# A change to a kernel

A Trainium2 kernel in raw Bass. Each change is traced through the code before it is run; then its result is given, and at the end why.

## The kernel

This version passes the check below. Parts that the changes do not touch are left out, as marked.

~~~python
from contextlib import ExitStack
import numpy as np
import concourse.bass as bass
from concourse import mybir
P = 128
F32 = mybir.dt.float32
BF16 = mybir.dt.bfloat16
ALU = mybir.AluOpType
ACT = mybir.ActivationFunctionType
AX = mybir.AxisListType
ds = bass.ds
BANK = 512
# ... lines 13 to 24 left out
def adaln_mamba_moe(nc, t, out, dbg=None):
    B, T, C = t["x"].shape
    KC = C // P
# ... lines 28 to 31 left out
    TAPS = t["conv_w"].shape[1]
    NT = T // P
    NTA = B * NT
    CH = T // BANK
    NE = t["smha_sim"].shape[1]
    HD = t["qkv"].shape[3]
    IM = t["w1"].shape[2]
    KI = IM // P
    QKV = 3 * HD
    SCALE = float(HD) ** -0.5
    TPC = BANK // P
# ... lines 43 to 45 left out
    with ExitStack() as whole:
        in_use = []
        def sem(name):
            in_use.append(nc.alloc_semaphore(name=name))
            return in_use[-1]
# ... lines 51 to 54 left out
        def sb(ctx, name, shape, dt=F32):
            return ctx.enter_context(nc.sbuf_tensor(name, shape, dt))
        def psum(ctx, name, shape, dt=F32):
            return ctx.enter_context(nc.psum_tensor(name, shape, dt))
# ... lines 59 to 64 left out
        ident = sb(whole, "ident", [P, P])
        a_neg = sb(whole, "a_neg", [P, ND, NS])
        simn = sb(whole, "simn", [P, 2, KC, NE])
# ... lines 68 to 70 left out
        st = sb(whole, "st", [P, NTA * 6])
        mean = sb(whole, "mean", [P, NTA])
        rstd = sb(whole, "rstd", [P, NTA])
        ssq = sb(whole, "ssq", [P, NTA])
        rnorm = sb(whole, "rnorm", [P, NTA])
        SA, CA, GA, SB, CB, GB = range(6)
        def tile(buf, i, width=C):
            return buf[:, ds(i * width, width)]
        def variance(then, std, diff, lo, hi):
            _, mean0, cv0, _, mean1, cv1 = (st[:].rearrange("p (t s) -> p s t", s=6)[:, v, lo:hi] for v in range(6))
            then(nc.vector.tensor_tensor(diff[:, lo:hi], mean0, mean1, ALU.subtract))
            then(nc.vector.tensor_tensor(mean[:, lo:hi], mean0, mean1, ALU.add))
            then(nc.vector.tensor_tensor(std[:, lo:hi], cv0, cv1, ALU.add))
            then(nc.vector.scalar_tensor_tensor(out=diff[:, lo:hi], in0=diff[:, lo:hi], scalar=0.25,
                                                in1=diff[:, lo:hi], op0=ALU.mult, op1=ALU.mult))
            then(nc.vector.tensor_scalar_mul(mean[:, lo:hi], mean[:, lo:hi], 0.5))
            then(nc.vector.tensor_scalar(std[:, lo:hi], std[:, lo:hi], 1.0 / C, EPS_LN, ALU.mult, ALU.add))
# ... lines 88 to 98 left out
            std = sb(ph, "std", [P, NTA])
            diff = sb(ph, "diff", [P, NTA])
# ... lines 101 to 188 left out
                def then(ins):
                    step[0] += 1
                    ins.then_inc(u_dve, 1)
                    dve.wait_ge(u_dve, step[0])
# ... lines 193 to 209 left out
        def gate_buffers(ctx, tag, n):
            shapes = {"lg": [P, n, NE], "l2": [P, n, NE], "mask": [P, n, NE], "one": [P, n, NE], "key": [P, n, NE],
                      "rank": [P, NE], "red": [P, 6, n]}
            return {name: sb(ctx, f"{tag}_{name}", shape) for name, shape in shapes.items()}
# ... lines 214 to 241 left out
        def gate_weights(then, which, lo, n, gb):
            l2, mask, red = gb["l2"], gb["mask"], gb["red"]
            out_w = rw[:, which, lo * NE:(lo + n) * NE].rearrange("p (t e) -> p t e", e=NE)
            then(nc.vector.tensor_tensor(l2[:], l2[:], mask[:], ALU.mult))
            then(nc.vector.tensor_reduce(red[:, 3, :], l2[:], AX.X, ALU.add))
            then(nc.vector.reciprocal(red[:, 4, :], red[:, 3, :]))
            then(nc.vector.tensor_tensor(out_w, l2[:], red[:, 4, :].unsqueeze(2).to_broadcast([P, n, NE]), ALU.mult))
        for b in range(B):
            lo = b * NT
            with ExitStack() as seq:
# ... lines 252 to 260 left out
                with ExitStack() as ph:
# ... lines 262 to 272 left out
                    NBR = 2 * TPC
# ... lines 274 to 315 left out
                    def _(pe):
# ... lines 317 to 369 left out
                        def turn_du(v):
# ... lines 371 to 376 left out
                            for j in range(TPC):
                                at = c * BANK + j * P
# ... lines 379 to 420 left out
                    def _(act):
                        def squares(c):
                            for p in range(TPC):
                                i = c * TPC + p
                                act.wait_ge(s_h, i + 1)
                                if i:
                                    act.wait_ge(s_sqn, i)
                                nc.scalar.activation(junk[:], h[c % HR][:, p * C:(p + 1) * C], ACT.Square,
                                                     accum_out=ssq[:, lo + i:lo + i + 1]).then_inc(s_sqn, 1)
# ... lines 430 to 440 left out
                        def keep_in(c):
                            for m in range(ND):
                                at = c * ND + m
# ... lines 444 to 541 left out
                    def _(dve):
                        step = [0]
                        def then(ins):
                            step[0] += 1
                            ins.then_inc(s_v, 1)
                            dve.wait_ge(s_v, step[0])
# ... lines 548 to 579 left out
                        def convolve(c):
                            for pair in range(0, ND, 2):
                                for k in range(TAPS):
                                    for j in range(2):
                                        m, at = pair + j, (c * ND + pair) * TAPS + 2 * k + j
# ... lines 585 to 649 left out
                with ExitStack() as ph:
# ... lines 651 to 666 left out
                    s_cb = [sem(f"z{b}_cb{r}") for r in range(2)]
# ... lines 668 to 778 left out
                    def _(dve):
# ... lines 780 to 782 left out
                        def step(c, n, q):
# ... lines 784 to 797 left out
                with ExitStack() as ph:
# ... lines 799 to 805 left out
                    if b == 0:
                        gsign = sb(ph, "gsign", [P, B, C])
                        gmag = sb(ph, "gmag", [P, B, C])
                        std = sb(ph, "std1", [P, NTA])
                        diff = sb(ph, "diff1", [P, NTA])
# ... lines 811 to 813 left out
                    s_wz, s_wo, s_z, s_zs, s_yt, s_yd, s_yg, s_o, s_x, s_cen, s_h, s_og, s_r, s_v, s_bn, s_var, s_std = (
# ... lines 815 to 828 left out
                    def _(pe):
                        def gate_and_turn(c):
                            for m in range(ND):
# ... lines 832 to 839 left out
                                at = c * ND + m
# ... lines 841 to 875 left out
                    def _(dve):
# ... lines 877 to 922 left out
                        step = [0]
                        def then(ins):
                            step[0] += 1
                            ins.then_inc(s_v, 1)
                            dve.wait_ge(s_v, step[0])
# ... lines 928 to 959 left out
                        if b == 0:
                            dve.wait_ge(s_std, 1)
                            then(nc.vector.reciprocal(rstd[:, NT:NTA], std[:, NT:NTA]))
            retire_semaphores()
        with ExitStack() as ffn:
# ... lines 965 to 984 stand in the diff
                    pst = [psum(pro, f"q_pst{p}", [P, 2, P]) for p in range(2)]
                    psn = psum(pro, "n1_psn", [P, BANK])
                    psl = psum(pro, "n1_psl", [P, BANK])
                    (s_wq, s_vec, s_bn, s_d, s_ve, s_sd, s_c, s_h, s_cn, s_nb, s_sq, s_tr, s_cp, s_lg, s_ga, s_gx,
                     s_rank, s_q, s_comb, s_t, s_a) = (sem("f_" + n) for n in (
                         "wq", "vec", "bn", "d", "ve", "sd", "c", "h", "cn", "nb", "sq", "tr", "cp", "lg", "ga", "gx",
# ... lines 991 to 1004 left out
                    def _(pool):
                        for e in range(NE):
                            nc.gpsimd.memset(gb["rank"][:, e:e + 1], float(NE - e)).then_inc(s_rank, 1)
                    @block.tensor
                    def _(pe):
                        def turn(i):
                            pe.wait_ge(s_nb, i + 1)
                            if 0 < i - GT or 2 <= i < GT:
                                pe.wait_ge(s_cp, i if i > GT else i - 1)
                            for k in range(KC):
                                last = nc.tensor.transpose(turned(i)[:, k * P:(k + 1) * P], nb[i % GT][:, k * P:(k + 1) * P],
                                                           ident[:])
                            last.then_inc(s_tr, 1)
# ... lines 1018 to 1024 stand in the diff
                            pe.wait_ge(s_comb, (i + 1) * NE)
                            if i >= 2:
                                pe.wait_ge(s_a, i - 1)
                            for s in range(2):
                                last = nc.tensor.transpose(pst[i % 2][:, s, :], acc[i % 2][:, s * HD:(s + 1) * HD],
# ... lines 1030 to 1033 left out
                        for i in range(GT):
                            logits(i)
                        pe.wait_ge(s_wq, 16 * 3 * KC)
                        for i in range(NTA):
                            g, j = divmod(i, GT)
                            for e in range(NE):
# ... lines 1040 to 1046 stand in the diff
                                    turn_qk(i - 1)
                                if g + 1 < NGR and j in (5, 6):
                                    ahead = (g + 1) * GT + (j - 5) * 4 + e // 2
                                    if e % 2 == 0:
                                        turn(ahead)
# ... lines 1052 to 1055 left out
                    def _(act):
                        roots = [0]
                        def root_of(lo):
                            roots[0] += 1
                            act.wait_ge(s_ve, roots[0])
                            nc.scalar.activation(std[:, lo:lo + GT], std[:, lo:lo + GT], ACT.Sqrt).then_inc(s_sd, 1)
                        def squares(i):
                            act.wait_ge(s_nb, i + 1)
                            if i:
                                act.wait_ge(s_sq, i)
                            nc.scalar.activation(junk[:], nb[i % GT][:], ACT.Square,
# ... lines 1067 to 1073 stand in the diff
                            act.wait_ge(s_sq, (g + 1) * GT)
                            nc.scalar.activation(gb["red"][:, 0, :], ssq[:, g * GT:(g + 1) * GT],
                                                 ACT.Sqrt).then_inc(s_ga, 1)
                        def gate_exp(g):
                            act.wait_ge(s_gx, g + 1)
                            nc.scalar.activation(gb["l2"][:], gb["l2"][:], ACT.Exp).then_inc(s_ga, 1)
                        def keep_qkv(i):
# ... lines 1081 to 1083 left out
                            nc.scalar.activation(tile(va, i, HD), acc[i % 2][:, 2 * HD:QKV], ACT.Copy).then_inc(s_a, 1)
# ... lines 1085 to 1115 left out
                    def _(dve):
                        step = [0]
                        def then(ins):
                            step[0] += 1
                            ins.then_inc(s_d, 1)
                            dve.wait_ge(s_d, step[0])
                        rows = [0, 0]
                        def stats(src, lo):
                            hi = lo + GT
                            for i in range(lo, hi):
                                rows[0] += 1
                                nc.vector.bn_stats(tile(st, i, 6), tile(src, i)).then_inc(s_bn, 1)
                            dve.wait_ge(s_bn, rows[0])
                            variance(then, std, diff, lo, hi)
                            nc.vector.tensor_tensor(std[:, lo:hi], std[:, lo:hi], diff[:, lo:hi],
                                                    ALU.add).then_inc(s_ve, 1)
# ... lines 1132 to 1146 left out
                        def layer_norm(lo, n):
                            for i in range(lo, lo + n):
                                if i >= GT:
                                    dve.wait_ge(s_tr, i - GT + 1)
                                    dve.wait_ge(s_sq, i - GT + 1)
                                nc.vector.scalar_tensor_tensor(out=nb[i % GT][:], in0=tile(hs, i),
                                                               scalar=mean[:, i:i + 1], in1=vec[:, 0, :],
                                                               op0=ALU.subtract, op1=ALU.mult).then_inc(s_cn, 1)
                            for i in range(lo, lo + n):
                                dve.wait_ge(s_cn, i + 1)
                                nc.vector.scalar_tensor_tensor(out=nb[i % GT][:], in0=nb[i % GT][:],
                                                               scalar=rstd[:, i:i + 1], in1=vec[:, 1, :],
                                                               op0=ALU.mult, op1=ALU.add).then_inc(s_nb, 1)
                        def gate_first(g):
                            dve.wait_ge(s_lg, (g + 1) * GT)
                            dve.wait_ge(s_ga, 2 * g + 1)
                            gate_mask(then, 0, g * GT, GT, gb, psl[:, g * GT * NE:(g + 1) * GT * NE]).then_inc(s_gx, 1)
                        def gate_second(g):
                            dve.wait_ge(s_ga, 2 * g + 2)
                            gate_weights(then, 0, g * GT, GT, gb)
# ... lines 1167 to 1193 left out
                        for i in range(NTA):
# ... lines 1195 to 1198 left out
                            if more:
# ... lines 1200 to 1206 left out
                                if j == 3:
                                    dve.wait_ge(s_h, ahead + GT)
# ... lines 1209 to 1212 left out
                                if j == 5:
                                    layer_norm(ahead + HALF, HALF)
                                if j == 7:
                                    gate_first(g + 1)
                            combine(i, NE // 2, NE)
# ... lines 1218 to 1226 stand in the diff
                    cmask_b = sb(ph, "cmask_b", [P, P], BF16)
                    ident_b = sb(ph, "ident_b", [P, P], BF16)
                    part_max = [sb(ph, f"part_max{p}", [P, CH]) for p in range(2)]
                    part_sum = [sb(ph, f"part_sum{p}", [P, CH]) for p in range(2)]
# ... lines 1231 to 1234 left out
                    PER = BANK // C
                    NP = NE // PER
                    pss = psum(ph, "pss", [P, CH * BANK])
# ... lines 1238 to 1243 stand in the diff
                    groups = [[(s, min(s + TPC, i % NT + 1)) for s in range(0, i % NT + 1, TPC)] for i in range(NTA)]
                    base = [sum(len(x) for x in groups[:i]) for i in range(NTA + 1)]
# ... lines 1246 to 1253 stand in the diff
                        pool.wait_ge(s_mask, 1)
                        nc.gpsimd.affine_select(out=cmask[:], in_=cmask[:], compare_op=ALU.is_ge, fill=NEG, base=0,
                                                pattern=[[-1, P]], channel_multiplier=1).then_inc(s_mask, 1)
# ... lines 1257 to 1262 stand in the diff
                            b, r = divmod(i, NT)
# ... lines 1264 to 1269 stand in the diff
                                                        start=True, stop=not diagonal)
                                if diagonal:
                                    last = nc.tensor.matmul(pss[:, r * P:(r + 1) * P], ident_b[:], cmask_b[:],
                                                            start=False, stop=True)
                                last.then_inc(s_s, 1)
                        def turn_weights(i, c):
                            s0, s1 = groups[i][c]
                            n = base[i] + c
                            pe.wait_ge(s_e, n + 1)
                            if n:
                                pe.wait_ge(s_c, n)
# ... lines 1281 to 1283 left out
                        def weighted_values(i):
                            b, r = divmod(i, NT)
                            pe.wait_ge(s_c, base[i + 1])
                            if i:
# ... lines 1288 to 1294 stand in the diff
                            pe.wait_ge(s_at, i + 1)
                            if i * NP + n >= 2:
                                pe.wait_ge(s_add, (i * NP + n - 1) * PER)
                            nc.tensor.matmul(psp[:, n % 2, :], aT[i % 2][:], wp[:, n * BANK:(n + 1) * BANK],
# ... lines 1299 to 1301 left out
                        for i in range(NTA + 2):
# ... lines 1303 to 1305 left out
                            for c in range(max(count, NP)):
                                if c < count:
                                    turn_weights(i - 1, c)
                                if i >= 2 and c < NP:
# ... lines 1310 to 1323 stand in the diff
                                act.wait_ge(s_m, (i - 1) * NP)
                            nc.scalar.activation(aT[i % 2][:], pso[:], ACT.Copy).then_inc(s_at, 1)
                        def exponents(i):
                            act.wait_ge(s_bias, i + 1)
                            if i >= 2:
                                act.wait_ge(s_tp, base[i - 1])
                                act.wait_ge(s_ri, 2 * (i - 1))
                            for c, (s0, s1) in enumerate(groups[i]):
                                nc.scalar.activation(pb[i % 2][:, s0 * P:s1 * P], pss[:, s0 * P:s1 * P], ACT.Exp,
                                                     bias=nbias[:, i % 2:i % 2 + 1], scale=SCALE,
                                                     accum_out=part_sum[i % 2][:, c:c + 1]).then_inc(s_e, 1)
                        for i in range(NTA + 2):
# ... lines 1336 to 1338 left out
                            if count:
                                keep_weights(i - 1, 0)
                            if i < NTA:
# ... lines 1342 to 1347 stand in the diff
                            p, n = i % 2, len(groups[i])
                            for c, (s0, s1) in enumerate(groups[i]):
                                dve.wait_ge(s_s, base[i] + c + 1)
                                nc.vector.reduce_max(part_max[p][:, c:c + 1], pss[:, s0 * P:s1 * P], AX.X).then_inc(s_d, 1)
                            dve.wait_ge(s_d, base[i] + i + n)
                            if i >= 2:
                                dve.wait_ge(s_e, base[i - 1])
                            nc.vector.reduce_max(top[:, p:p + 1], part_max[p][:, 0:n], AX.X).then_inc(s_d, 1)
                            dve.wait_ge(s_d, base[i] + i + n + 1)
# ... lines 1357 to 1364 left out
                        def scale_gates(i):
# ... lines 1366 to 1368 left out
                            nc.vector.tensor_scalar(rwn[i % 2][:], rw[:, 0, i * NE:(i + 1) * NE], rinv[:, i:i + 1], None,
                                                    ALU.mult).then_inc(s_rw, 1)
                        def combine(i, n):
                            dve.wait_ge(s_m, i * NP + n + 1)
                            dve.wait_ge(s_rw, i + 1)
                            for x in range(PER):
                                e = n * PER + x
                                if e:
                                    dve.wait_ge(s_add, i * NE + e)
                                nc.vector.scalar_tensor_tensor(
# ... lines 1379 to 1384 stand in the diff
                            if i >= 2:
                                for n in range(NP):
                                    combine(i - 2, n)
# ... lines 1388 to 1423 stand in the diff
                                     resid[:, c * (TPC * C):(c + 1) * (TPC * C)]
                                     .rearrange("p (t c) -> p t c", c=C)).then_inc(s_out, 16)
# ... lines 1426 to 1456 stand in the diff
                        pe.wait_ge(s_g, (c * NE + e + 1) * KI)
                        for i in range(TPC):
                            if i % TPB == 0 and c * NE + e >= 2:
# ... lines 1460 to 1471 stand in the diff
                            if c * NE + e + 1 < NCH * NE:
# ... lines 1473 to 1511 stand in the diff
                            if c * NE + e >= 2:
                                act.wait_ge(s_dn, (c * NE + e - 1) * TPC)
                            for m in range(KI):
                                at = (c * NE + e) * KI + m
                                act.wait_ge(s_up, at + 1)
# ... lines 1517 to 1570 stand in the diff
                            done = (c * NE + e) * TPC + i + 1
                            if i % TPB == 0:
                                dve.wait_ge(s_dn, done + (TPB - 1))
                            if e:
                                dve.wait_ge(s_cb, done - TPC)
# ... lines 1576 to 1606 stand in the diff
                        nc.gpsimd.tensor_tensor(resid[:, cols], resid[:, cols], hs[:, cols], ALU.add).then_inc(s_r, 1)
def kernel(**inputs):
    import concourse.bacc as _bacc
# ... lines 1610 to 1633 left out
~~~

## The check

Each version is built for the chip and then run in the instruction-level simulator with its race detector on. The run must end, and the outputs must be finite and agree with the reference within bounds. A version can fail by a data race, a semaphore race, a deadlock, NaN or inf, wrong values, a read of memory that it has not written, or a refusal by the build. The simulator fills memory that was never written with NaN and refuses most reads of bytes that still belong to an earlier tile.

## Change 1, to the kernel above

~~~diff
--- before.py
+++ after.py
@@ -965,20 +965,114 @@
             hs = sb(ffn, "hs", [P, NTA * C])
             rw = sb(ffn, "rw", [P, 2, NTA * NE])
             vec = sb(ffn, "vec", [P, 4, C])
+            GT = 8
+            EARLY = 4
+            NCH = B * CH
+            LOG = KC * P
+            nT = sb(ffn, "nT", [P, KC, NTA * P])
+            nb = [sb(ffn, f"f_nb{p}", [P, C]) for p in range(GT)]
+            junk = sb(ffn, "f_junk", [P, C])
+            std = sb(ffn, "f_std", [P, NTA])
+            diff = sb(ffn, "f_diff", [P, NTA])
+            n2 = gate_buffers(ffn, "n2", TPC)
+            shared = sb(ffn, "shared", [P, KC * NE * QKV])
+            wq = shared[:].rearrange("p (k e q) -> p k e q", k=KC, e=NE)
+            wp = shared[:, 0:NE * C]
+            EXPERT = KC * IM + KI * C
+            w1, w2 = [], []
+            for e in range(EARLY):
+                at = NE * C + e * EXPERT
+                w1.append(shared[:, at:at + KC * IM].rearrange("p (k i) -> p k i", k=KC))
+                w2.append(shared[:, at + KC * IM:at + EXPERT].rearrange("p (k c) -> p k c", k=KI))
+            (e_bn, e_d, e_ve, e_sd, e_cn, e_nb, e_sq, e_tr, e_cp, e_lg, e_ga, e_gx, e_rank, e_seen) = (
+                sem("e_" + n) for n in ("bn", "d", "ve", "sd", "cn", "nb", "sq", "tr", "cp", "lg", "ga", "gx",
+                                        "rank", "seen"))
+            e_w = [sem(f"e_w{e}") for e in range(NE)]
+            e_step = [0]
+            def load_expert(sp, e):
+                sp.dma_start(w1[e], t["w1"][e].rearrange("(k p) i -> p k i", p=P)).then_inc(e_w[e], 16)
+                sp.dma_start(w2[e], t["w2"][e].rearrange("(k p) c -> p k c", p=P)).then_inc(e_w[e], 16)
+            def e_then(dve, ins):
+                e_step[0] += 1
+                ins.then_inc(e_d, 1)
+                dve.wait_ge(e_d, e_step[0])
+            def e_stats(dve, c):
+                lo, hi = c * TPC, (c + 1) * TPC
+                for i in range(lo, hi):
+                    nc.vector.bn_stats(tile(st, i, 6), tile(hs, i)).then_inc(e_bn, 1)
+                dve.wait_ge(e_bn, hi)
+                variance(lambda ins: e_then(dve, ins), std, diff, lo, hi)
+                nc.vector.tensor_tensor(std[:, lo:hi], std[:, lo:hi], diff[:, lo:hi], ALU.add).then_inc(e_ve, 1)
+            def e_layer_norm(dve, c):
+                lo, hi = c * TPC, (c + 1) * TPC
+                dve.wait_ge(e_sd, c + 1)
+                e_then(dve, nc.vector.reciprocal(rstd[:, lo:hi], std[:, lo:hi]))
+                for i in range(lo, hi):
+                    if c:
+                        dve.wait_ge(e_tr, i - TPC + 1)
+                        dve.wait_ge(e_sq, i - TPC + 1)
+                    nc.vector.scalar_tensor_tensor(out=nb[i % TPC][:], in0=tile(hs, i), scalar=mean[:, i:i + 1],
+                                                   in1=vec[:, 2, :], op0=ALU.subtract,
+                                                   op1=ALU.mult).then_inc(e_cn, 1)
+                for i in range(lo, hi):
+                    dve.wait_ge(e_cn, i + 1)
+                    nc.vector.scalar_tensor_tensor(out=nb[i % TPC][:], in0=nb[i % TPC][:],
+                                                   scalar=rstd[:, i:i + 1], in1=vec[:, 3, :],
+                                                   op0=ALU.mult, op1=ALU.add).then_inc(e_nb, 1)
+            def e_gate_first(dve, c, bank):
+                dve.wait_ge(e_lg, (c + 1) * TPC)
+                dve.wait_ge(e_ga, 2 * c + 1)
+                gate_mask(lambda ins: e_then(dve, ins), 1, c * TPC, TPC, n2, bank[:, LOG:LOG + TPC * NE]).then_inc(e_gx, 1)
+            def e_gate_second(dve, c):
+                dve.wait_ge(e_ga, 2 * c + 2)
+                gate_weights(lambda ins: e_then(dve, ins), 1, c * TPC, TPC, n2)
+                dve.sem_inc(e_seen, 1)
+            def e_turn(pe, i, bank):
+                pe.wait_ge(e_nb, i + 1)
+                if i:
+                    pe.wait_ge(e_cp, i)
+                for k in range(KC):
+                    last = nc.tensor.transpose(bank[:, k * P:(k + 1) * P], nb[i % TPC][:, k * P:(k + 1) * P],
+                                               ident[:])
+                last.then_inc(e_tr, 1)
+            def e_logits(pe, i, bank):
+                pe.wait_ge(e_cp, i + 1)
+                if i >= TPC:
+                    pe.wait_ge(e_seen, i // TPC)
+                at = LOG + (i % TPC) * NE
+                for k in range(KC):
+                    last = nc.tensor.matmul(bank[:, at:at + NE], nT[:, k, i * P:(i + 1) * P],
+                                            simn[:, 1, k, :], start=(k == 0), stop=(k == KC - 1))
+                last.then_inc(e_lg, 1)
+            def e_root_of(act, c):
+                act.wait_ge(e_ve, c + 1)
+                nc.scalar.activation(std[:, c * TPC:(c + 1) * TPC], std[:, c * TPC:(c + 1) * TPC],
+                                     ACT.Sqrt).then_inc(e_sd, 1)
+            def e_squares(act, i):
+                act.wait_ge(e_nb, i + 1)
+                if i:
+                    act.wait_ge(e_sq, i)
+                nc.scalar.activation(junk[:], nb[i % TPC][:], ACT.Square,
+                                     accum_out=ssq[:, i:i + 1]).then_inc(e_sq, 1)
+            def e_keep_turned(act, i, bank):
+                act.wait_ge(e_tr, i + 1)
+                nc.scalar.activation(nT[:, :, i * P:(i + 1) * P],
+                                     bank[:, 0:KC * P].rearrange("p (k n) -> p k n", k=KC),
+                                     ACT.Copy).then_inc(e_cp, 1)
+            def e_gate_root(act, c):
+                act.wait_ge(e_sq, (c + 1) * TPC)
+                nc.scalar.activation(n2["red"][:, 0, :], ssq[:, c * TPC:(c + 1) * TPC],
+                                     ACT.Sqrt).then_inc(e_ga, 1)
+            def e_gate_exp(act, c):
+                act.wait_ge(e_gx, c + 1)
+                nc.scalar.activation(n2["l2"][:], n2["l2"][:], ACT.Exp).then_inc(e_ga, 1)
             with ExitStack() as att:
                 qT = sb(att, "qT", [P, NTA * P])
                 kT = sb(att, "kT", [P, NTA * P])
                 va = sb(att, "va", [P, NTA * HD])
                 with ExitStack() as pro:
-                    GT = 8
                     NGR = NTA // GT
                     RING = 4
-                    wq = sb(pro, "wq", [P, KC, NE, QKV])
-                    n1T = sb(pro, "n1T", [P, KC, NTA * P])
-                    nb = [sb(pro, f"f_nb{p}", [P, C]) for p in range(GT)]
-                    junk = sb(pro, "f_junk", [P, C])
-                    std = sb(pro, "f_std", [P, NTA])
-                    diff = sb(pro, "f_diff", [P, NTA])
                     acc = [sb(pro, f"q_acc{p}", [P, QKV]) for p in range(2)]
                     gb = gate_buffers(pro, "n1", GT)
                     psq = psum(pro, "psq", [P, RING, BANK])
@@ -1018,7 +1112,7 @@
                         def logits(i):
                             pe.wait_ge(s_cp, i + 1)
                             for k in range(KC):
-                                last = nc.tensor.matmul(psl[:, i * NE:(i + 1) * NE], n1T[:, k, i * P:(i + 1) * P],
+                                last = nc.tensor.matmul(psl[:, i * NE:(i + 1) * NE], nT[:, k, i * P:(i + 1) * P],
                                                         simn[:, 0, k, :], start=(k == 0), stop=(k == KC - 1))
                             last.then_inc(s_lg, 1)
                         def turn_qk(i):
@@ -1040,7 +1134,7 @@
                                 if i * NE + e >= RING:
                                     pe.wait_ge(s_comb, i * NE + e - RING + 1)
                                 for k in range(KC):
-                                    last = nc.tensor.matmul(psq[:, e % RING, 0:QKV], n1T[:, k, i * P:(i + 1) * P],
+                                    last = nc.tensor.matmul(psq[:, e % RING, 0:QKV], nT[:, k, i * P:(i + 1) * P],
                                                             wq[:, k, e, :], start=(k == 0), stop=(k == KC - 1))
                                 last.then_inc(s_q, 1)
                                 if e == NE // 2 - 1 and i:
@@ -1067,7 +1161,7 @@
                                                  accum_out=ssq[:, i:i + 1]).then_inc(s_sq, 1)
                         def keep_turned(i):
                             act.wait_ge(s_tr, i + 1)
-                            nc.scalar.activation(n1T[:, :, i * P:(i + 1) * P],
+                            nc.scalar.activation(nT[:, :, i * P:(i + 1) * P],
                                                  turned(i)[:, 0:KC * P].rearrange("p (k n) -> p k n", k=KC),
                                                  ACT.Copy).then_inc(s_cp, 1)
                         def gate_root(g):
@@ -1218,9 +1312,9 @@
                             if more and j == 7:
                                 gate_second(g + 1)
                 with ExitStack() as ph:
-                    wp = sb(ph, "wp", [P, NE * C])
-                    pb = [sb(ph, f"pb{p}", [P, T]) for p in range(2)]
-                    pT = [sb(ph, f"pT{p}", [P, NT, P]) for p in range(2)]
+                    pb = [nT[:, p, NTA * P - T:NTA * P] for p in range(2)]
+                    pT = [nT[:, g // 3, (g % 3 + 1) * BANK:(g % 3 + 2) * BANK].rearrange("p (j n) -> p j n", n=P)
+                          for g in range(CH)]
                     rwn = [sb(ph, f"rwn{p}", [P, NE]) for p in range(2)]
                     aT = [sb(ph, f"aT{p}", [P, P]) for p in range(2)]
                     cmask = sb(ph, "cmask", [P, P])
@@ -1238,6 +1332,8 @@
                     pst = psum(ph, "a_pst", [P, TPC, P])
                     pso = psum(ph, "a_pso", [P, P])
                     psp = psum(ph, "psp", [P, 2, BANK])
+                    spare = pss[:, (CH - 1) * BANK:CH * BANK]
+                    EMPTY = NT + 4
                     s_wp, s_mask, s_s, s_d, s_bias, s_e, s_tp, s_c, s_ri, s_pv, s_rw, s_at, s_m, s_add = (
                         sem("a_" + n) for n in ("wp", "mask", "s", "d", "bias", "e", "tp", "c", "ri", "pv", "rw", "at",
                                                 "m", "add"))
@@ -1246,8 +1342,12 @@
                     block = ph.enter_context(nc.Block())
                     @block.sync
                     def _(sp):
-                        sp.dma_start(wp[:].rearrange("p (e c) -> p e c", c=C),
+                        sp.dma_start(wp.rearrange("p (e c) -> p e c", c=C),
                                      t["o_proj"].rearrange("e h c -> h e c")).then_inc(s_wp, 16)
+                        for e in range(EARLY):
+                            load_expert(sp, e)
+                        for e in range(EARLY):
+                            sp.wait_ge(e_w[e], 32)
                     @block.gpsimd
                     def _(pool):
                         nc.gpsimd.memset(cmask[:], 0.0).then_inc(s_mask, 1)
@@ -1257,6 +1357,8 @@
                         pool.wait_ge(s_mask, 2)
                         nc.gpsimd.tensor_copy(cmask_b[:], cmask[:]).then_inc(s_mask, 1)
                         nc.gpsimd.tensor_copy(ident_b[:], ident[:]).then_inc(s_mask, 1)
+                        for e in range(NE):
+                            nc.gpsimd.memset(n2["rank"][:, e:e + 1], float(NE - e)).then_inc(e_rank, 1)
                     @block.tensor
                     def _(pe):
                         def scores(i):
@@ -1264,6 +1366,8 @@
                             for c, (s0, s1) in enumerate(groups[i]):
                                 if i and c < len(groups[i - 1]):
                                     pe.wait_ge(s_e, base[i - 1] + c + 1)
+                                elif i > NT and c == CH - 1:
+                                    pe.wait_ge(e_seen, 1)
                                 diagonal = s1 == r + 1
                                 last = nc.tensor.matmul(pss[:, s0 * P:s1 * P], qT[:, i * P:(i + 1) * P],
                                                         kT[:, b * T + s0 * P:b * T + s1 * P],
@@ -1288,7 +1392,7 @@
                                 pe.wait_ge(s_at, i)
                             for s in range(r + 1):
                                 last = nc.tensor.matmul(pso[:], va[:, (b * NT + s) * HD:(b * NT + s + 1) * HD],
-                                                        pT[i % 2][:, s, :],
+                                                        pT[s // TPC][:, s % TPC, :],
                                                         start=(s == 0), stop=(s == r))
                             last.then_inc(s_pv, 1)
                         def project(i, n):
@@ -1310,14 +1414,20 @@
                                     project(i - 2, c)
                             if count:
                                 weighted_values(i - 1)
+                            if i == EMPTY:
+                                pe.wait_ge(s_e, base[NT])
+                            if EMPTY <= i < EMPTY + TPC:
+                                e_turn(pe, i - EMPTY, spare)
+                            if EMPTY < i <= EMPTY + TPC:
+                                e_logits(pe, i - EMPTY - 1, spare)
                     @block.scalar
                     def _(act):
                         def keep_weights(i, c):
                             s0, s1 = groups[i][c]
-                            if i >= 2:
-                                act.wait_ge(s_pv, i - 1)
+                            if i:
+                                act.wait_ge(s_pv, i)
                             act.wait_ge(s_tp, base[i] + c + 1)
-                            nc.scalar.activation(pT[i % 2][:, s0:s1, :], pst[:, 0:s1 - s0, :], ACT.Copy).then_inc(s_c, 1)
+                            nc.scalar.activation(pT[c][:, 0:s1 - s0, :], pst[:, 0:s1 - s0, :], ACT.Copy).then_inc(s_c, 1)
                         def keep_output(i):
                             act.wait_ge(s_pv, i + 1)
                             if i >= 2:
@@ -1342,6 +1452,17 @@
                                 exponents(i)
                             for c in range(1, count):
                                 keep_weights(i - 1, c)
+                            if i == TPC + 6:
+                                e_root_of(act, 0)
+                            if i == TPC + 10:
+                                for p in range(TPC):
+                                    e_squares(act, p)
+                            if i == TPC + 11:
+                                e_gate_root(act, 0)
+                            if EMPTY <= i < EMPTY + TPC:
+                                e_keep_turned(act, i - EMPTY, spare)
+                            if i == EMPTY + TPC + 2:
+                                e_gate_exp(act, 0)
                     @block.vector
                     def _(dve):
                         def softmax_bias(i):
@@ -1379,6 +1500,7 @@
                                     out=tile(hs, i), in0=psp[:, n % 2, x * C:(x + 1) * C],
                                     scalar=rwn[i % 2][:, e:e + 1], in1=tile(hs, i),
                                     op0=ALU.mult, op1=ALU.add).then_inc(s_add, 1)
+                        dve.wait_ge(e_rank, NE)
                         for i in range(NTA + 2):
                             if i < NTA:
                                 softmax_bias(i)
@@ -1388,36 +1510,31 @@
                             if 1 <= i <= NTA:
                                 inverse_sum(i - 1)
                                 scale_gates(i - 1)
+                            if i == TPC + 4:
+                                dve.wait_ge(s_add, TPC * NE)
+                                e_stats(dve, 0)
+                            if i == TPC + 8:
+                                e_layer_norm(dve, 0)
+                            if i == EMPTY + TPC + 2:
+                                e_gate_first(dve, 0, spare)
+                            if i == EMPTY + TPC + 3:
+                                e_gate_second(dve, 0)
             with ExitStack() as ph:
-                NCH = B * CH
                 UNITS = 3
-                w1 = sb(ph, "w1", [P, KC, NE, IM])
-                w2 = sb(ph, "w2", [P, KI, NE, C])
-                n2T = sb(ph, "n2T", [P, KC, NTA * P])
-                nb = [sb(ph, f"e_nb{p}", [P, C]) for p in range(TPC)]
-                junk = sb(ph, "e_junk", [P, C])
-                std = sb(ph, "e_std", [P, NTA])
-                diff = sb(ph, "e_diff", [P, NTA])
-                gb = gate_buffers(ph, "n2", TPC)
+                for e in range(EARLY, NE):
+                    w1.append(sb(ph, f"w1_{e}", [P, KC, IM])[:])
+                    w2.append(sb(ph, f"w2_{e}", [P, KI, C])[:])
                 inter = [sb(ph, f"inter{p}", [P, KI, BANK]) for p in range(2)]
                 psg = [psum(ph, f"psg{x}", [P, BANK]) for x in range(UNITS)]
                 psx = psum(ph, "e_psx", [P, BANK])
                 psm = psum(ph, "psm", [P, 2, TPC, C])
-                LOG = KC * P
-                (s_w, s_bn, s_d, s_ve, s_sd, s_cn, s_nb, s_sq, s_tr, s_cp, s_lg, s_ga, s_gx, s_rank, s_seen,
-                 s_up, s_g, s_dn, s_cb, s_f, s_r, s_out) = (sem("e_" + n) for n in (
-                     "w", "bn", "d", "ve", "sd", "cn", "nb", "sq", "tr", "cp", "lg", "ga", "gx", "rank", "seen",
-                     "up", "g", "dn", "cb", "f", "r", "out"))
+                s_up, s_g, s_dn, s_cb, s_f, s_r, s_out = (sem("e_" + n) for n in ("up", "g", "dn", "cb", "f", "r", "out"))
                 block = ph.enter_context(nc.Block())
                 out_rows = out.rearrange("b (t p) c -> p (b t) c", p=P)
                 @block.sync
                 def _(sp):
-                    for k in range(KC):
-                        sp.dma_start(w1[:, k], t["w1"][:, k * P:(k + 1) * P, :]
-                                     .rearrange("e p i -> p e i")).then_inc(s_w, 16)
-                    for k in range(KI):
-                        sp.dma_start(w2[:, k], t["w2"][:, k * P:(k + 1) * P, :]
-                                     .rearrange("e p c -> p e c")).then_inc(s_w, 16)
+                    for e in range(EARLY, NE):
+                        load_expert(sp, e)
                     for c in range(NCH):
                         sp.wait_ge(s_r, c + 1)
                         sp.dma_start(out_rows[:, c * TPC:(c + 1) * TPC, :],
@@ -1426,31 +1543,16 @@
                     sp.wait_ge(s_out, 16 * NCH)
                 @block.tensor
                 def _(pe):
-                    def turn(i):
-                        pe.wait_ge(s_nb, i + 1)
-                        if i:
-                            pe.wait_ge(s_cp, i)
-                        for k in range(KC):
-                            last = nc.tensor.transpose(psx[:, k * P:(k + 1) * P], nb[i % TPC][:, k * P:(k + 1) * P],
-                                                       ident[:])
-                        last.then_inc(s_tr, 1)
-                    def logits(i):
-                        pe.wait_ge(s_cp, i + 1)
-                        if i >= TPC:
-                            pe.wait_ge(s_seen, i // TPC)
-                        at = LOG + (i % TPC) * NE
-                        for k in range(KC):
-                            last = nc.tensor.matmul(psx[:, at:at + NE], n2T[:, k, i * P:(i + 1) * P],
-                                                    simn[:, 1, k, :], start=(k == 0), stop=(k == KC - 1))
-                        last.then_inc(s_lg, 1)
                     def up(c, e):
+                        if c == 0:
+                            pe.wait_ge(e_w[e], 32)
                         for m in range(KI):
                             at = (c * NE + e) * KI + m
                             if at >= UNITS:
                                 pe.wait_ge(s_g, at - UNITS + 1)
                             for k in range(KC):
-                                last = nc.tensor.matmul(psg[at % UNITS][:], w1[:, k, e, m * P:(m + 1) * P],
-                                                        n2T[:, k, c * BANK:(c + 1) * BANK],
+                                last = nc.tensor.matmul(psg[at % UNITS][:], w1[e][:, k, m * P:(m + 1) * P],
+                                                        nT[:, k, c * BANK:(c + 1) * BANK],
                                                         start=(k == 0), stop=(k == KC - 1))
                             last.then_inc(s_up, 1)
                     def down(c, e):
@@ -1460,12 +1562,8 @@
                                 pe.wait_ge(s_cb, (c * NE + e - 2) * TPC + i + TPB)
                             for m in range(KI):
                                 last = nc.tensor.matmul(psm[:, e % 2, i, :], inter[e % 2][:, m, i * P:(i + 1) * P],
-                                                        w2[:, m, e, :], start=(m == 0), stop=(m == KI - 1))
+                                                        w2[e][:, m, :], start=(m == 0), stop=(m == KI - 1))
                             last.then_inc(s_dn, 1)
-                    for i in range(TPC):
-                        turn(i)
-                        logits(i)
-                    pe.wait_ge(s_w, 16 * (KC + KI))
                     up(0, 0)
                     for c in range(NCH):
                         for e in range(NE):
@@ -1473,39 +1571,11 @@
                                 up(c + (e + 1) // NE, (e + 1) % NE)
                             down(c, e)
                             if c + 1 < NCH and 3 <= e <= 6:
-                                logits((c + 1) * TPC + e - 3)
+                                e_logits(pe, (c + 1) * TPC + e - 3, psx)
                             if c + 1 < NCH and 2 <= e <= 5:
-                                turn((c + 1) * TPC + e - 2)
+                                e_turn(pe, (c + 1) * TPC + e - 2, psx)
                 @block.scalar
                 def _(act):
-                    def root_of(c):
-                        act.wait_ge(s_ve, c + 1)
-                        nc.scalar.activation(std[:, c * TPC:(c + 1) * TPC], std[:, c * TPC:(c + 1) * TPC],
-                                             ACT.Sqrt).then_inc(s_sd, 1)
-                    def squares(i):
-                        act.wait_ge(s_nb, i + 1)
-                        if i:
-                            act.wait_ge(s_sq, i)
-                        nc.scalar.activation(junk[:], nb[i % TPC][:], ACT.Square,
-                                             accum_out=ssq[:, i:i + 1]).then_inc(s_sq, 1)
-                    def keep_turned(i):
-                        act.wait_ge(s_tr, i + 1)
-                        nc.scalar.activation(n2T[:, :, i * P:(i + 1) * P],
-                                             psx[:, 0:KC * P].rearrange("p (k n) -> p k n", k=KC),
-                                             ACT.Copy).then_inc(s_cp, 1)
-                    def gate_root(c):
-                        act.wait_ge(s_sq, (c + 1) * TPC)
-                        nc.scalar.activation(gb["red"][:, 0, :], ssq[:, c * TPC:(c + 1) * TPC],
-                                             ACT.Sqrt).then_inc(s_ga, 1)
-                    def gate_exp(c):
-                        act.wait_ge(s_gx, c + 1)
-                        nc.scalar.activation(gb["l2"][:], gb["l2"][:], ACT.Exp).then_inc(s_ga, 1)
-                    root_of(0)
-                    for i in range(TPC):
-                        squares(i)
-                        keep_turned(i)
-                    gate_root(0)
-                    gate_exp(0)
                     for c in range(NCH):
                         more = c + 1 < NCH
                         for e in range(NE):
@@ -1517,54 +1587,18 @@
                                 nc.scalar.activation(inter[e % 2][:, m, :], psg[at % UNITS][:],
                                                      ACT.Gelu).then_inc(s_g, 1)
                             if more and e == 1:
-                                root_of(c + 1)
+                                e_root_of(act, c + 1)
                             if more and e == 2:
                                 for i in range(TPC):
-                                    squares((c + 1) * TPC + i)
+                                    e_squares(act, (c + 1) * TPC + i)
                             if more and 3 <= e <= 6:
-                                keep_turned((c + 1) * TPC + e - 3)
+                                e_keep_turned(act, (c + 1) * TPC + e - 3, psx)
                             if more and e == 3:
-                                gate_root(c + 1)
+                                e_gate_root(act, c + 1)
                             if more and e == 7:
-                                gate_exp(c + 1)
+                                e_gate_exp(act, c + 1)
                 @block.vector
                 def _(dve):
-                    step = [0]
-                    def then(ins):
-                        step[0] += 1
-                        ins.then_inc(s_d, 1)
-                        dve.wait_ge(s_d, step[0])
-                    def stats(c):
-                        lo, hi = c * TPC, (c + 1) * TPC
-                        for i in range(lo, hi):
-                            nc.vector.bn_stats(tile(st, i, 6), tile(hs, i)).then_inc(s_bn, 1)
-                        dve.wait_ge(s_bn, hi)
-                        variance(then, std, diff, lo, hi)
-                        nc.vector.tensor_tensor(std[:, lo:hi], std[:, lo:hi], diff[:, lo:hi], ALU.add).then_inc(s_ve, 1)
-                    def layer_norm(c):
-                        lo, hi = c * TPC, (c + 1) * TPC
-                        dve.wait_ge(s_sd, c + 1)
-                        then(nc.vector.reciprocal(rstd[:, lo:hi], std[:, lo:hi]))
-                        for i in range(lo, hi):
-                            if c:
-                                dve.wait_ge(s_tr, i - TPC + 1)
-                                dve.wait_ge(s_sq, i - TPC + 1)
-                            nc.vector.scalar_tensor_tensor(out=nb[i % TPC][:], in0=tile(hs, i), scalar=mean[:, i:i + 1],
-                                                           in1=vec[:, 2, :], op0=ALU.subtract,
-                                                           op1=ALU.mult).then_inc(s_cn, 1)
-                        for i in range(lo, hi):
-                            dve.wait_ge(s_cn, i + 1)
-                            nc.vector.scalar_tensor_tensor(out=nb[i % TPC][:], in0=nb[i % TPC][:],
-                                                           scalar=rstd[:, i:i + 1], in1=vec[:, 3, :],
-                                                           op0=ALU.mult, op1=ALU.add).then_inc(s_nb, 1)
-                    def gate_first(c):
-                        dve.wait_ge(s_lg, (c + 1) * TPC)
-                        dve.wait_ge(s_ga, 2 * c + 1)
-                        gate_mask(then, 1, c * TPC, TPC, gb, psx[:, LOG:LOG + TPC * NE]).then_inc(s_gx, 1)
-                    def gate_second(c):
-                        dve.wait_ge(s_ga, 2 * c + 2)
-                        gate_weights(then, 1, c * TPC, TPC, gb)
-                        dve.sem_inc(s_seen, 1)
                     def combine(c, e):
                         for i in range(TPC):
                             at = c * TPC + i
@@ -1576,31 +1610,24 @@
                             nc.vector.scalar_tensor_tensor(
                                 out=tile(hs, at), in0=psm[:, e % 2, i, :], scalar=rw[:, 1, at * NE + e:at * NE + e + 1],
                                 in1=tile(hs, at), op0=ALU.mult, op1=ALU.add).then_inc(s_cb, 1)
-                    dve.wait_ge(s_rank, NE)
-                    stats(0)
-                    layer_norm(0)
-                    gate_first(0)
-                    gate_second(0)
                     for c in range(NCH):
                         more = c + 1 < NCH
                         for e in range(NE):
                             combine(c, e)
                             if more and e == 0:
-                                stats(c + 1)
+                                e_stats(dve, c + 1)
                             if more and e == 1:
-                                layer_norm(c + 1)
+                                e_layer_norm(dve, c + 1)
                             if more and e == 6:
-                                gate_first(c + 1)
+                                e_gate_first(dve, c + 1, psx)
                         dve.wait_ge(s_cb, (c + 1) * NE * TPC)
                         span = hs[:, c * (TPC * C):(c + 1) * (TPC * C)].rearrange("p (t c) -> p t c", c=C)
                         nc.vector.tensor_tensor(span, span, mod[:, c // CH, GB, :].unsqueeze(1)
                                                 .to_broadcast([P, TPC, C]), ALU.mult).then_inc(s_f, 1)
                         if more:
-                            gate_second(c + 1)
+                            e_gate_second(dve, c + 1)
                 @block.gpsimd
                 def _(pool):
-                    for e in range(NE):
-                        nc.gpsimd.memset(gb["rank"][:, e:e + 1], float(NE - e)).then_inc(s_rank, 1)
                     for c in range(NCH):
                         pool.wait_ge(s_f, c + 1)
                         cols = slice(c * (TPC * C), (c + 1) * (TPC * C))
~~~

### Trace

1. The hunks in order:
   - 965: GT, EARLY and NCH move up. `nT`, `nb`, `junk`, `std`, `diff`, `n2` and `shared` now live for all of `ffn`. `wq`, `wp` and four experts become views of `shared`. The `e_*` semaphores and helpers are defined here.
   - 1018, 1040, 1067: `n1T` becomes `nT`.
   - 1218: `pb` and `pT` become views of `nT`, and `pT` is no longer double buffered.
   - 1238, 1246, 1257: `spare` is the last bank of `pss`, `EMPTY = NT + 4`, expert loads on sync, rank memsets on gpsimd.
   - 1264, 1288, 1310, 1342, 1379, 1388: an `e_seen` wait in `scores`, single `pT`, and norm/gate work for chunk 0 inside attention.
   - 1388 to 1576: the expert phase loses its prologue and calls the `e_*` helpers with `psx`.

2. Sizes. `psm` is `[P, 2, TPC, C]` beside four other banks; with TPC = 4, C = 256 fills eight banks, giving KC = 2 and LOG = 256. `rstd[:, NT:NTA]` under `b == 0` gives B = 2. `pss` has CH banks beside four others, so CH = 4 fits: NT = 16, NTA = 32, EMPTY = 20. HD = 128 follows from the `[P, P]` attention tiles, and NE = 8 from the e = 7 branch. These are readings from shapes, since the defining inputs are not printed.

3. Does `shared` hold its views? It has 2·8·384 = 6144 columns. `wp` takes 2048; with IM = 256, EXPERT = 512 + 512 = 1024, and 2048 + 4·1024 = 6144. It fits exactly. The DMAs over old `wq` bytes run in the attention block, after the prologue block has ended. Each expert has its own `e_w[e]` with two increments of 16, and `up(0, e)` waits for 32.

4. Do the `nT` views overlap? Per k row there are 4096 columns. `pb[p]` is columns 2048 to 4096 of row p. `pT[0..2]` are 512 to 1024, 1024 to 1536 and 1536 to 2048 of row 0; `pT[3]` is 512 to 1024 of row 1. `e_keep_turned` writes 0 to 512 of both rows. All are disjoint and fp32.

5. Can the single `pT` be overwritten early? `keep_weights(i, c)` has `act.wait_ge(s_pv, i)`, so `weighted_values(i - 1)` has finished. At ACT trip 10, `keep_weights(9, 0)` needs s_pv = 9, given by `weighted_values(8)` on PE trip 9. That one needs s_c of tile 8 from ACT trip 9. No cycle.

6. Norm of chunk 0. At DVE trip 8, combine has covered tiles 0 to 6, and `dve.wait_ge(s_add, TPC * NE)` asks for 32 of 56. Tiles 0 to 3 of `hs` are complete. `e_ve` reaches 1, ACT trip 10 takes the root, `e_sd` = 1 meets DVE trip 12, and `e_nb` = 4 meets the squares on ACT trip 14. `e_ga` becomes 1 at ACT trip 15. Each producer sits at an earlier trip than its consumer. `n2["rank"]` is written by gpsimd, and `dve.wait_ge(e_rank, NE)` closes that read.

7. Is `spare` free at PE trip 20? Tile 15 is the last of sequence 0 to use bank 3; `pe.wait_ge(s_e, base[NT])` covers its exponent reads, and these follow the DVE maxima through `s_bias`. Sequence 1 needs a fourth group first at r = 12, i = 28. There `len(groups[27])` is 3, so the new `elif` waits `e_seen` 1. That increment comes on DVE trip 27 after `e_gate_second`. `e_gate_first` on trip 26 needs e_lg = 4 from PE trip 24. ACT trip 26 waits for `e_gx` after issuing its own exponents and weights, so `project(24)` and its combine are not held. No deadlock is found. The few lines calling `scores` are left out; calls at trip i are consistent with the rest.

8. Who touches bank 3 during trips 20 to 24? `spare[:, 0:256]` takes the transposes, `spare[:, 256:288]` the logits: one 2 KiB bank.
   - PE 20: `e_turn(0)`.
   - ACT 20: `e_keep_turned(0)`, e_cp = 1.
   - PE 21: `e_turn(1)` waits e_cp 1, writes and raises e_tr to 2. Next is `e_logits(0)`, whose wait `pe.wait_ge(e_cp, i + 1)` is again e_cp 1, already met.
   - ACT 21: `act.wait_ge(e_tr, i + 1)` with i = 1 is met at e_tr 2, and it reads `bank[:, 0:KC * P]`.

   Is the ACT read of tile 1 ordered against the PE matmuls of logits 0? The read waits on the transpose only. The matmuls wait on the preceding copy only. `e_cp` 2 is awaited first at `e_turn(2)` on PE trip 22, after `e_logits(0)`. So nothing orders the two.

9. Does disjointness of columns help? The columns differ (0 to 255 against 256 to 263), but both accesses cover all 128 partitions of one bank. The Trainium skill's PSUM page says that a TensorE write and a ScalarE read in one bank and quadrant collide even at disjoint columns, and that semaphores should guard by bank and quadrant.

10. Could another chain order them by accident? ACT trip 21 issues its `keep_weights(20, ...)` before `e_keep_turned(1)`. PE waits for s_c of tile 20 in `weighted_values(20)` before `e_turn(1)`. So ACT is typically already at the e_tr wait when the transpose ends, just as PE goes on into the two matmuls. That brings the accesses close rather than separating them. Trips 22 and 23 repeat it with turn 2 / logits 1 and turn 3 / logits 2; trip 24 has logits 3 alone, after e_cp 4.

11. The removed prologue ran `turn(i)` then `logits(i)`, and `logits(i)` waited for the copy of that same tile, so the bank was never shared. The retained expert loop calls `e_logits` before `e_turn`, so at e = 3 logits 4 waits e_cp 5 and only then is tile 5 turned; clean. Only the attention loop has turn first and the previous tile's logits second.

12. Remaining places. In the expert phase, e_cp, e_tr, e_sq and e_seen continue from 4, 4, 4 and 1, matching `e_turn(4)`, `e_layer_norm(1)` and `e_logits(4)`. Semaphore names `e_up` to `e_out` do not repeat earlier ones. The prologue gains only the small `n2` buffers; attention trades 40 KiB of `wp`, `pb` and `pT` for about 65 KiB that the prologue already held. A full SBUF total cannot be formed.

13. Forecast: spaces, counts and data ordering close, and the one open pair is ACT's `e_keep_turned(1)` reading bank 3 against PE's `e_logits(0)` writing it. It should be reported as a PSUM bank conflict at trip 21. The remaining doubt is whether accesses this short, at disjoint columns, are reported; values would otherwise be correct.

Verdict before the run: it fails with a data race (chance of passing: 32 in 100).

### Result

The version failed with a data race.

~~~text
PsumBankConflict: PSUM bank conflict (core 0): Activation READ(pss) and the earlier PE WRITE(pss) both use PSUM bank 3, partitions 0-31, and nothing orders them: the earlier instruction is PE instruction #18266 and engine Activation is only synchronized with PE instructions through #18264.
Prior Instruction I-25033 :  PE Matmult out=[dt.float32@pss_set+1792:[[2048, 128], [1, 8]]] in=[dt.float32@simn_set+24:[[32, 128], [1, 8]], dt.float32@nT_set+4096:[[8192, 128], [1, 128]]] start_tensor_calc=False stop_tensor_calc=True tile_size=(128, 128) tile_position=(0, 0)  update:S[e_lg]++1
Current Instruction I-25925 : ACT Activation wait:S[e_tr]>=2 out=[dt.float32@nT_set+128:[[8192, 128], [4096, 2], [1, 128]]] in=[dt.float32@pss_set+1536:[[2048, 128], [1, 256]], 0, 1, 0] func=ActivationFunctionType.Copy  update:S[e_cp]++1
~~~

## Trying a fix

Step 8 found this fault. The earlier PE write at `pss_set+1792`, reading `nT_set+4096`, is the k = 1 matmul of `e_logits(0)`; the ACT read at `pss_set+1536`, waiting `S[e_tr]>=2` and writing `nT_set+128`, is `e_keep_turned(1)`. Step 11 gives the order to restore.

~~~diff
--- before.py
+++ after.py
@@ -1417,8 +1417,8 @@
                             if i == EMPTY:
                                 pe.wait_ge(s_e, base[NT])
+                            if EMPTY < i <= EMPTY + TPC:
+                                e_logits(pe, i - EMPTY - 1, spare)
                             if EMPTY <= i < EMPTY + TPC:
                                 e_turn(pe, i - EMPTY, spare)
-                            if EMPTY < i <= EMPTY + TPC:
-                                e_logits(pe, i - EMPTY - 1, spare)
                     @block.scalar
                     def _(act):
~~~

Each `e_logits` now follows the copy of its own tile and precedes the next transpose on PE, so `e_tr` covers both for the next ACT copy. Trips 21 to 23 are all mended, and trip 24 has logits alone. No count or space changes; `e_cp` 1 still comes from ACT trip 20, so no cycle arises. The remaining risk is a second fault hidden behind this one, in the reused `nT` views or the later `scores` waits. Chance of passing: 87 in 100.

The patched version passed the check.

The run confirms that issuing `e_logits` before `e_turn` clears the reported conflict and that no second fault was hidden behind it in the simulator; the patched version was not run on a chip. The patch cures the fault. It gives up only the overlap of the logits with the next tile's copy, which is the conflict itself. The message reported trip 21; trips 22 and 23 share the mended lines. The printed expert loop needs no change.

## Why change 1 failed

The deciding rule, in the Trainium skill's PSUM page and in the message, is that accesses collide by bank and quadrant, not by address. Its TensorE page says that matmuls complete in program order, so an `e_tr` increment covers logits issued before the transpose. Before the change, `logits(i)` ran before `turn(i + 1)`.

On a chip (not run) an overlap would raise `PSUM_COLLISION`, and the PSUM page measured mostly wrong data for colliding reads.

The trace in hindsight. Steps 8, 9 and 11 decided the case and hold: the missing order, the bank rule, and the order that the repair adopts. One detail of step 1 is wrong, without bearing on the cause: the diff moves `GT` and `NCH` up, but it removes no `EARLY` line, so `EARLY` is added, not moved.

The message confirms KC = 2, NE = 8, bank 3, LOG = 256 and the 4096-column rows of `nT`. It settles step 13's doubt: so short a write at disjoint columns is reported. The patched version settles, for the simulator, the space and deadlock doubts of steps 3, 7 and 12.

IM = 256 in step 3 is a guess that no printed line fixes. Step 7 relied partly on left-out lines: the `s_bias` increments and the calls to `scores`.

To carry over. When two PE jobs write the same quadrant of one PSUM bank in a pipelined loop, check that each ScalarE or VectorE access there is ordered after every PE write issued before it, and that the next PE write is ordered after that access, whichever columns each uses.
